# A change to a kernel

A Trainium2 kernel in raw Bass. Each change is traced through the code before it is run; then its result is given, and at the end why.

## The inputs

From the reference program:

~~~python
kernel_name = 'mk_xattn_ffn_d4_seqx_r8_9af2fc'
~~~

The reference program's inputs, by name, type and shape:

~~~text
x: float32 [16, 256, 128]
ctx_512: float32 [16, 1601, 64]
L0_xattn_Wk: float32 [128, 128]
L0_xattn_bk: float32 [128]
L0_xattn_Wq: float32 [128, 128]
L0_xattn_bq: float32 [128]
L0_xattn_Wv: float32 [128, 128]
L0_xattn_bv: float32 [128]
L0_xattn_Wck: float32 [64, 128]
L0_xattn_bck: float32 [128]
L0_xattn_Wcq: float32 [128, 128]
L0_xattn_bcq: float32 [128]
L0_xattn_Wcv: float32 [64, 128]
L0_xattn_bcv: float32 [128]
L0_xattn_Wp: float32 [128, 128]
L0_xattn_bp: float32 [128]
L0_ffn_hasher_w: float32 [32, 128]
L0_ffn_keys: float32 [32, 32]
L0_ffn_values_down: float32 [32, 128, 32]
L0_ffn_values_up: float32 [32, 32, 128]
L0_ffn_scale: float32 [1]
L1_xattn_Wq: float32 [128, 128]
L1_xattn_Wkv: float32 [256, 64]
L1_xattn_Wo: float32 [128, 128]
L1_ffn_w1: float32 [512, 128]
L1_ffn_conv_w: float32 [512, 1, 3]
L1_ffn_conv_b: float32 [512]
L1_ffn_w2: float32 [128, 512]
L2_xattn_ln1_g: float32 [128]
L2_xattn_ln1_b: float32 [128]
L2_xattn_ln2_g: float32 [128]
L2_xattn_ln2_b: float32 [128]
L2_xattn_a1_wq: float32 [16, 128, 32]
L2_xattn_a1_wk: float32 [16, 128, 32]
L2_xattn_a1_wv: float32 [16, 128, 32]
L2_xattn_a1_li1_w: float32 [512, 128]
L2_xattn_a1_li1_b: float32 [128]
L2_xattn_a1_lnx_g: float32 [128]
L2_xattn_a1_lnx_b: float32 [128]
L2_xattn_a1_lny_g: float32 [128]
L2_xattn_a1_lny_b: float32 [128]
L2_xattn_a1_ln3_g: float32 [128]
L2_xattn_a1_ln3_b: float32 [128]
L2_xattn_a1_li2_w: float32 [128, 512]
L2_xattn_a1_li2_b: float32 [512]
L2_xattn_a1_li3_w: float32 [512, 128]
L2_xattn_a1_li3_b: float32 [128]
L2_xattn_a2_wq: float32 [16, 128, 32]
L2_xattn_a2_wk: float32 [16, 64, 32]
L2_xattn_a2_wv: float32 [16, 64, 32]
L2_xattn_a2_li1_w: float32 [512, 128]
L2_xattn_a2_li1_b: float32 [128]
L2_xattn_a2_lnx_g: float32 [128]
L2_xattn_a2_lnx_b: float32 [128]
L2_xattn_a2_lny_g: float32 [64]
L2_xattn_a2_lny_b: float32 [64]
L2_xattn_a2_ln3_g: float32 [128]
L2_xattn_a2_ln3_b: float32 [128]
L2_xattn_a2_li2_w: float32 [128, 512]
L2_xattn_a2_li2_b: float32 [512]
L2_xattn_a2_li3_w: float32 [512, 128]
L2_xattn_a2_li3_b: float32 [128]
L2_ffn_Wg: float32 [8, 128]
L2_ffn_ln_scale: float32 [8, 128]
L2_ffn_ln_bias: float32 [8, 128]
L2_ffn_W1: float32 [8, 128, 32]
L2_ffn_b1: float32 [8, 32]
L2_ffn_W2: float32 [8, 32, 128]
L2_ffn_b2: float32 [8, 128]
L3_xattn_Wq: float32 [128, 128]
L3_xattn_bq: float32 [128]
L3_xattn_Wk: float32 [64, 128]
L3_xattn_bk: float32 [128]
L3_xattn_Wv: float32 [64, 128]
L3_xattn_bv: float32 [128]
L3_xattn_Wo: float32 [128, 128]
L3_xattn_bo: float32 [128]
L3_ffn_Wg: float32 [16, 128]
L3_ffn_We_gate: float32 [16, 64, 128]
L3_ffn_We_up: float32 [16, 64, 128]
L3_ffn_We_down: float32 [16, 128, 64]
L3_ffn_Ws_gate: float32 [256, 128]
L3_ffn_Ws_up: float32 [256, 128]
L3_ffn_Ws_down: float32 [128, 256]
L3_ffn_Wsg: float32 [1, 128]
~~~

## The kernel

This version passes the check below. Parts that the changes do not touch are left out, as marked.

~~~python
from contextlib import ExitStack
import concourse.bass as bass
from concourse import mybir
F32 = mybir.dt.float32
BF16 = mybir.dt.bfloat16
U32 = mybir.dt.uint32
ALU = mybir.AluOpType
ACT = mybir.ActivationFunctionType
AX = mybir.AxisListType
P = 128
BATCH, TOK, C, CC, NKEY = 16, 256, 128, 64, 1601
HEADS = 16
QUADS = HEADS // 4
QT = TOK // P
FTOK = 512
FT = FTOK // P
FSTEPS = BATCH * TOK // FTOK
EPS = 1e-5
K_PART = (0, 0, 0, 1, 1, 2)
# ... lines 20 to 26 stand in the diff
    n = (nk + 511) // 512
    cuts = [nk * i // n for i in range(n + 1)]
    return [(cuts[i], cuts[i + 1] - cuts[i]) for i in range(n)]
class Sems:
    def __init__(self, nc, ctx, stage, names):
        self.work = {n: ctx.enter_context(nc.semaphore(f"{stage}_{n}")) for n in names + ["iter_done"]}
# ... lines 33 to 61 left out
def load_weights(nc, ctx, stage, pairs, prepare=None):
    s_w = ctx.enter_context(nc.semaphore(f"{stage}_weights"))
    s_c = ctx.enter_context(nc.semaphore(f"{stage}_constants"))
    with nc.Block() as block:
        @block.sync
        def _(sp):
# ... lines 68 to 72 left out
        def _(pool):
# ... lines 74 to 76 left out
def ln_stats(dve, S, L, tiles, rows=None):
    for t, x in enumerate(tiles):
        ins = dve.bn_stats(L.st[0:x.shape[0], t, :], x)
    L.chain(ins)
    for t, x in enumerate(tiles):
        ins = dve.bn_aggr(L.mv[0:x.shape[0], t, :], L.st[0:x.shape[0], t, :])
    ins.then_inc(S["ln_var"], 1)
    L.count += 1
    dve.wait_ge(S["ln_rstd"], L.count)
def ln_apply(dve, L, t, out, x):
    n = x.shape[0]
    return dve.tensor_scalar(out, x, L.mv[0:n, t, 0:1], L.rs[0:n, t, 0:1], ALU.subtract, ALU.mult)
def ln_rstd(pool, S, L, k, nt):
# ... lines 90 to 92 left out
    pool.tensor_tensor(L.rs[:, 0:nt, :], L.ve[:, 0:nt, :], L.mh[:, 0:nt, :], ALU.pow).then_inc(S["ln_rstd"], 1)
LN_SEMS = ["ln_var", "ln_eps", "ln_rstd"]
class LnMem:
    def __init__(self, sb, n):
        self.n = n
        self.st = sb("ln_st", [P, n, 6])
# ... lines 99 to 105 left out
    def begin(self, chain):
        self.chain, self.count = chain, 0
class Source:
    def __init__(self, nk, mask, idx0, unit0, quad0):
        self.nk, self.mask = nk, mask
        self.tiles, self.chunks = key_tiles(nk), key_chunks(nk)
        self.T = len(self.tiles)
        self.NU = QT * 4 * len(self.chunks)
        self.idx0, self.unit0, self.quad0 = idx0, unit0, quad0
    def unit(self, k):
        nc_ = len(self.chunks)
        return k // (4 * nc_), k // nc_ % 4, k % nc_
class Core:
    def __init__(self, G, sb, scale, bufs):
        self.S4, self.bank, self.ident = G.S4, G.bank, G.ident
        self.scale = scale
        self.probs = sb("probs", [P, bufs, 4 * TOK])
        self.unit_max = sb("unit_max", [P, QT, 4, 4])
        self.negmax = sb("negmax", [P, QT, 4])
        self.negmax_row = sb("negmax_row", [4, 2, TOK], BF16)
PIECES = 4
class Ev:
    def __init__(self, kind, s=None, g=0, t=0, i=0, k=0, nxt=False, job=None, src=0, j=0, c=0, part=0, quad=0, r=0):
# ... lines 129 to 213 stand in the diff
    for e in plan:
        if e.kind == "pv":
            quad = sources.index(e.s) * QUADS + e.g
            e.taken = len(taken)
            e.pv = pv_of[e.i] = len(pv_of) + 1
            e.masked = masked_of.get(e.i)
            e.emptied = emptied.get((e.batch - 1, quad))
            if e.t == e.s.T - 1:
                taken[e.batch, quad] = len(taken) + 1
        if e.kind == "unit":
            a = e.s.row_tile(e.k)
            e.u, e.last = u, e.r == 1
            e.of_row = by_row[a]
            by_row[a] += 1
            u += 1
        if e.kind in SIDE8:
# ... lines 230 to 241 stand in the diff
            turned_at[q] = n
            q += 1
        if e.kind == "row":
            e.q = turns[e.s, e.g, e.batch]
# ... lines 246 to 258 stand in the diff
        super().__init__(nk, mask, 0, 0, 0)
        self.full = nk // 512
        self.chunks = [(512 * c, min(512, nk - 512 * c)) for c in range((nk + 511) // 512)]
        self.NU = QT * 4
        self.UNITS = QT * 4 * self.full + 2
    def row_tile(self, k):
        return k % 2
    def unit8(self, k):
        if self.full and k >= QT * 4 * self.full:
            return None, None, k % 2, self.full
        j, rest = k // 2 % 2, k // 4
        return rest % QT, j, k % 2, rest // QT
def attention8(nc, G, stage, x_in, x_out, w, with_self):
    sources = [Source8(NKEY, None)] + [Source8(TOK, "causal")] * with_self
    ns = len(sources)
    cross = sources[0]
# ... lines 275 to 277 left out
    W = KW + ns * TOK
# ... lines 279 to 282 left out
    with ExitStack() as ctx:
        sb = Mem(nc, ctx, stage)
        A = Core(G, sb, 8 ** -0.5, BUFS8)
        unit_max = sb("unit_max2", [P, 2, QT, 4, 4])
        x_sb = [sb(f"x{p}", [P, QT, C]) for p in range(2)]
        ctxT = [sb(f"ctxT{p}", [CC, NKEY]) for p in range(2)]
        x_res, res = sb("x_res", [P, QT, C]), sb("res", [P, QT, C])
        xn = sb("xn", [P, QT, C])
# ... lines 291 to 293 left out
        stack = [sb(f"stack{p}", [P, HEADS // 2, W], BF16) for p in range(2)]
        v_sb = [[sb(f"v_sb{i}{p}", [P, s.T, HEADS, V8]) for i, s in enumerate(sources)] for p in range(2)]
# ... lines 296 to 302 left out
        L = LnMem(sb, QT)
# ... lines 304 to 310 left out
        wq, wk = ([turned[f"{n}_{x}"] for x in "cs"[0:ns]] for n in ("wq", "wk"))
        wv, bq, bk, bv = ([W_sb[f"{n}_{x}"] for x in "cs"[0:ns]] for n in ("wv", "bq", "bk", "bv"))
        score_bank = [G.S4[:, 0, 0, :], G.S4[:, 0, 1, :], G.S4[:, 1, 0, :]]
        max_bank = [G.S4[:, 1, 1, :], G.bank[2][:, :], G.bank[3][:, :]]
        out_bank, side_bank = G.bank[0], G.bank[1]
        S = Sems(nc, ctx, stage, ["ones_in", "ahead_in", "x_res_in", "ln_done", "side_ps", "side_done", "part0", "left",
                                  "part1", "part2", "parts_out", "stacked_first", "stacked_rest", "max_in0", "max_in1", "max_scores0", "max_scores1",
                                  "max_taken", "max_rows", "scores0", "scores1", "probs", "masked", "pv", "heads_out",
                                  "x_out", "dve_own"] + LN_SEMS)
# ... lines 320 to 329 left out
        with nc.Block() as block:
            @block.tensor
            def _(pe):
# ... lines 333 to 340 left out
            def _(dve):
# ... lines 342 to 353 left out
        def rows(a, depth):
            return slice(64 * a, 64 * a + depth)
        def keys_of(s, qt, c):
            c0, n = s.chunks[c]
# ... lines 358 to 366 left out
        def quad_of(e):
            return idx(e) * QUADS + e.g
        def is_tail(e):
            return e.s is cross and e.s.unit8(e.k)[0] is None
# ... lines 371 to 377 stand in the diff
                eng.wait_ge(S["parts_out"], 16 * outs * made)
            eng.tensor_copy(parts[:, 0, c], qk[:, c]).then_inc(S["part0"], 1)
# ... lines 380 to 385 left out
        plan, n_turns = schedule8(sources)
        steps_in = sum(s.T for s in sources) * QUADS
        outs = SLOTS * (2 + with_self)
        def program_sync(sp):
            for held in stack:
                for a in range(2):
                    sp.dma_start(held[64 * a + 48:64 * a + 64, :, 0:KW],
# ... lines 393 to 402 stand in the diff
                        sp.wait_ge(S["stacked_first"], 32 * made)
                        sp.wait_ge(S["stacked_rest"], 96 * made)
                    for slot in range(SLOTS):
                        if K_PART[slot] == e.part:
                            sp.dma_start(stack_dram[slot][:, 0:NKEY], parts[:, e.part, 0:NKEY]).then_inc(S["parts_out"], 16)
                if e.kind == "write_q":
                    sp.wait_ge(S[f"part{e.part}"], n_pieces * (made + 1))
                    for slot in range(SLOTS):
                        if Q_PART[slot] == e.part:
                            sp.dma_start(stack_dram[slot][:, KW:W], parts[:, e.part, KW:W]).then_inc(S["parts_out"], 16)
# ... lines 413 to 441 stand in the diff
                    if e.k == 0:
                        pe.wait_ge(S["stacked_rest" if e.g else "stacked_first"], (96 if e.g else 32) * (e.batch + 1))
                    if e.u >= 3:
                        pe.wait_ge(S["max_taken"], e.u - 2)
                    qt, j, a, c = e.s.unit8(e.k)
                    bank, c0 = max_bank[e.u % 3], q_col[idx(e)]
# ... lines 448 to 455 left out
                    else:
                        k0, n = keys_of(e.s, qt, c)
# ... lines 458 to 461 left out
                if e.kind == "scores":
                    k0, n = e.s.tiles[e.t]
                    k0 += k_col[idx(e)]
                    if e.i >= 1:
                        pe.wait_ge(S["probs"], 2 * e.i - 1)
                    if e.turn is not None:
                        pe.wait_ge(S[f"max_in{e.turn % 2}"], rows_in(e.turn))
                    q0, c0 = first_query(e.s, e.t), q_col[idx(e)]
# ... lines 470 to 477 stand in the diff
                    n, held = e.s.tiles[e.t][1], e.i % BUFS8
                    v = v_sb[b][idx(e)]
                    if e.s.mask:
                        pe.wait_ge(S["masked"], e.masked)
                    else:
                        pe.wait_ge(S["probs"], 2 * e.i + 2)
                    if e.t == 0 and e.taken >= 1:
                        pe.wait_ge(S["heads_out"], e.taken)
                    q0 = first_query(e.s, e.t)
# ... lines 487 to 491 left out
                    ins.then_inc(S["pv"], 1)
                if e.kind in SIDE8:
                    if e.n >= 1:
                        pe.wait_ge(S["side_done"], e.n)
                    if e.kind == "turn":
                        pe.wait_ge(S["max_rows"], e.q + 1)
                        for qt in range(QT):
                            ins = pe.transpose(side_bank[0:4, qt * P:(qt + 1) * P], A.negmax[:, qt, :], A.ident[:, :])
                    if e.kind == "k_cross":
# ... lines 501 to 511 stand in the diff
                        for t in range(QT):
                            ins = pe.transpose(side_bank[:, t * P:(t + 1) * P], xn[:, t, :], A.ident[:, :])
# ... lines 514 to 522 left out
                    if e.kind == "quad_out":
                        pe.wait_ge(S["heads_out"], e.taken)
# ... lines 525 to 532 left out
                                            start=True, stop=True)
                    ins.then_inc(S["side_ps"], 1)
# ... lines 535 to 562 stand in the diff
                            act.wait_ge(S[f"max_in{e.q % 2}"], rows_in(e.q - 2))
                        ins = act.activation(A.negmax_row[0:4, e.q % 2, :], side_bank[0:4, 0:TOK], ACT.Copy)
                    if e.kind == "k_cross":
                        if e.c == 0 and made >= 1:
                            act.wait_ge(S["part2"], n_pieces * made)
                        c = piece(e.c)
                        n = c.stop - c.start
                        ins = act.activation(qk[:, c], side_bank[:, 0:n], ACT.Identity, bias=bk[0][:, 0:1])
# ... lines 571 to 577 stand in the diff
                    if e.kind == "heads_turned":
                        ins = act.activation(attnT[:, :], side_bank[:, 0:TOK], ACT.Copy)
                    if e.kind == "q":
                        for i in range(ns):
                            ins = act.activation(qk[:, q_col[i]:q_col[i] + TOK], side_bank[:, i * TOK:(i + 1) * TOK],
                                                 ACT.Identity, bias=bq[i][:, 0:1])
# ... lines 584 to 597 stand in the diff
                    dve.wait_ge(S[f"max_scores{a}"], e.of_row + 1)
                    if is_tail(e):
                        ins = dve.tensor_reduce(unit_max[:, e.g % 2, :, 2 * a:2 * a + 2, c],
                                                bank[:, 0:4 * tail_keys].rearrange("p (t j n) -> p t j n", t=QT, j=2), AX.X, ALU.max)
                    elif e.s.mask == "causal":
# ... lines 603 to 605 left out
                        ins = dve.tensor_tensor_reduce(junk[:, e.u % 2, 0:n], bank[:, 0:n], G.past[:, qt, 0:n], 1.0, -3.0e38,
                                                       ALU.add, ALU.max, unit_max[:, e.g % 2, qt, 2 * a + j, c:c + 1])
                    else:
                        ins = dve.tensor_reduce(unit_max[:, e.g % 2, qt, 2 * a + j, c:c + 1], bank[:, 0:e.s.chunks[c][1]], AX.X, ALU.max)
                    ins.then_inc(S["max_taken"], 1)
                    if e.last:
                        dve.wait_ge(S["max_taken"], e.u + 1)
                        dve.tensor_reduce(A.negmax[:, :, :], unit_max[:, e.g % 2, :, :, 0:len(e.s.chunks)], AX.X, ALU.max,
                                          negate=True).then_inc(S["max_rows"], 1)
                if e.kind == "split" and made == 0:
                    split(dve, e)
                if e.kind == "ln_stats":
# ... lines 618 to 624 stand in the diff
                    ins.then_inc(S["ln_var"], 1)
# ... lines 626 to 634 stand in the diff
                    chain(dve.reciprocal(inv[:, :, :, :], got[:, :, :, 8:9]))
                    out = attn[:, :, 32 * g:32 * g + 32].rearrange("p t (h d) -> p h t d", d=8)
                    to = out if i == 0 else more[:, :, :, :]
                    ins = dve.tensor_tensor(to, got[:, :, :, 0:8], inv[:, :, :, 0:1].to_broadcast([P, 4, QT, 8]), ALU.mult)
                    if i:
                        chain(ins)
# ... lines 641 to 650 stand in the diff
                    dve.wait_ge(S["side_ps"], e.n + 1)
                    ins = dve.tensor_tensor(res[:, :, :].rearrange("p t c -> p (t c)"), side_bank[:, 0:TOK],
                                            x_res[:, :, :].rearrange("p t c -> p (t c)"), ALU.add)
                    ins.then_inc(S["side_done"], 1)
# ... lines 655 to 661 stand in the diff
                    if s.mask:
                        pool.wait_ge(S["probs"], 2 * i + 2)
                        q0 = first_query(s, e.t)
                        some = A.probs[0:n, b, :].rearrange("p (h q) -> p h q", q=TOK)[:, :, q0:q0 + P]
                        pool.affine_select(out=some, in_=some, pattern=[[0, 4], [1, P]], compare_op=ALU.is_ge, fill=0.0,
                                           base=q0 - k0, channel_multiplier=-1).then_inc(S["masked"], 1)
                        pool.wait_ge(S["masked"], e.masked)
                if e.kind == "ln_rstd":
                    ln_rstd(pool, S, L, made, QT)
                    pool.wait_ge(S["ln_rstd"], made + 1)
# ... lines 672 to 674 left out
        with nc.Block() as block:
            @block.sync
            def _(sp):
                program_sync(sp)
            @block.tensor
            def _(pe):
                program_pe(pe)
            @block.scalar
            def _(act):
                program_act(act)
            @block.vector
            def _(dve):
                program_dve(dve)
            @block.gpsimd
            def _(pool):
# ... lines 690 to 700 left out
        self.own = own
        self.pairs = [(t, min(t + 2, self.T)) for t in range(0, self.T, 2)]
        self.chunks = [(512 * c, min(512, nk - 512 * c)) for c in range((nk + 511) // 512)]
        self.full = nk // 512
        self.NU = 4 if own else QT * 4 * self.full + 4
# ... lines 706 to 711 left out
def segment32(s, cur):
    with_tail, with_core, with_next, with_ahead = cur >= 1, 0 <= cur < BATCH, 0 <= cur + 1 < BATCH, cur + 2 < BATCH
    steps = [(g, j) for g in range(QUADS) for j in range(len(s.pairs))]
    n_steps, per_quad = len(steps), len(s.pairs)
    at, units_at = {}, {}
    def put(i, slot, kind, **k):
        at.setdefault((i, slot), []).append(Ev(kind, **k))
    def prepare(i, slot, nxt, kind, **k):
        ahead = i < 0
# ... lines 721 to 724 left out
    if s.own:
# ... lines 726 to 729 left out
        for g in range(QUADS):
            step, late = (g + 1) % QUADS, g == QUADS - 1
            prepare(step, 2, not late, "qk", g=g)
            step, late = (g + 2) % QUADS, g >= QUADS - 2
# ... lines 734 to 739 left out
    else:
# ... lines 741 to 750 left out
        for quad in range(1, QUADS + 1):
            g, base, nxt = quad % QUADS, per_quad * (quad - 1), quad == QUADS
# ... lines 753 to 763 left out
    plan, zero = [Ev("begin")], cur * n_steps
    last = max([n_steps - 1] * with_core + [LAG32 - 1] * with_tail + [i for i, _ in at] + list(units_at))
    for i in range(last + 1):
        units, k = units_at.get(i, []), i - LAG32
# ... lines 768 to 770 left out
        if not s.own and by_part[0] and not any(e.kind in SIDE32 for e in at.get((i - 1, 2), []) + at.get((i, 0), [])):
            by_part[0][0].lent = True
        plan += at.get((i, 0), []) + by_part[0]
        pv = with_core and 0 <= k < n_steps - LAG32 or with_tail and -LAG32 <= k < 0
# ... lines 775 to 791 left out
        e.cur = cur
        e.batch = cur
        if e.kind in AHEAD32 and not (s.own and e.kind == "x_turned"):
# ... lines 795 to 799 left out
        elif e.kind in ("pv", "sums", "take", "norm"):
            e.batch = e.i // n_steps
    return plan
def schedule32(s):
    plan = [e for cur in range(-2, BATCH + 1) for e in segment32(s, cur)]
    n = u = casts = takes = 0
    used, uses = [0, 0, 0], [0, 0, 0]
    side, cast, rows, summed, added = {}, {}, {}, {}, {}
# ... lines 808 to 812 left out
        if e.kind in SIDE32:
# ... lines 814 to 825 left out
        if e.kind in ("q", "k"):
# ... lines 827 to 855 left out
        if e.kind in ("take", "norm"):
            e.takes = takes
    return plan
def heads32(nc, G, stage, x_in, x1_out, x_out, w, own):
    nk, cy = (TOK, C) if own else (NKEY, CC)
    s = Source32(nk, own)
    T = s.T
    sets = 2 if own else 1
    scale = D32 ** -0.5
    tail_keys = nk - 512 * s.full
    with ExitStack() as ctx:
        sb = Mem(nc, ctx, stage)
        x_sb = [sb(f"x{p}", [P, QT, C]) for p in range(2)]
        x_res, res = sb("x_res", [P, QT, C]), sb("res", [P, QT, C])
# ... lines 870 to 880 left out
        v_sb = sb("v_sb", [P, 2, T, HEADS * D32])
        unit_max = sb("unit_max", [P, 2, QT, 4, 4])
        negmax = sb("negmax", [P, 2, QT, P])
        negmax_row = sb("negmax_row", [P, sets, QUADS, TOK], BF16)
        probs = sb("probs", [P, BUFS32, 4, 2, TOK])
# ... lines 886 to 895 left out
        L = LnMem(sb, QT if own else T + QT)
        score_bank = [G.S4[:, h // 2, h % 2, :] for h in range(4)]
        out_bank, side_bank, max_bank = G.bank[0], G.bank[1], G.bank[2:4] + G.bank[1:2]
        n_tiles = T + QT
        ln_piece = [range(n_tiles * j // LN_PIECES, n_tiles * (j + 1) // LN_PIECES) for j in range(LN_PIECES)]
        S = Sems(nc, ctx, stage, ["x_in", "ctx_in", "ahead_in0", "ahead_in1", "x_res_in", "x1", "x1_out", "ln_stats", "ln_done", "side_ps",
                                  "side_done", "cast", "max_scores0", "max_scores1", "max_scores2", "max_taken", "max_rows", "scores0",
                                  "scores1", "scores2", "scores3", "probs", "added", "kept", "sums", "heads_out", "normed",
                                  "x_out", "dve_own", "ln_minus", "ln_shift"] + LN_SEMS)
# ... lines 905 to 917 left out
        def rows(h):
            return slice(D32 * h, D32 * h + D32)
# ... lines 920 to 934 left out
        def load(sp, b, p, sem):
            sp.dma_start(x_sb[p][:, :, :], x_in[b].rearrange("(t p) c -> p t c", p=P)).then_inc(S[sem], 16)
# ... lines 937 to 941 left out
        plan = schedule32(s)
        def program_sync(sp):
            load(sp, 0, 0, "x_in")
            for e in plan:
                prev, then = e.cur - 1, e.cur + 3
                if e.kind == "begin":
                    if prev >= 0:
                        if own:
                            sp.wait_ge(S["x1_out"], 16 * (prev + 1))
                        sp.dma_start(x_res[:, :, :], (x1_out if own else x_in)[prev].rearrange("(t p) c -> p t c", p=P)
                                     ).then_inc(S["x_res_in"], 16)
                    if then < BATCH:
                        if own and e.cur >= -1:
                            sp.wait_ge(S["x1"], e.cur + 2)
                        elif e.after:
                            sp.wait_ge(S["side_ps"], e.after)
# ... lines 958 to 961 left out
                if e.kind == "proj":
                    sp.wait_ge(S["side_done"], e.n + 1)
                    sp.dma_start(x_out[e.batch].rearrange("(t p) c -> p t c", p=P), res[:, :, :]).then_inc(S["x_out"], 16)
            if own:
                sp.wait_ge(S["x1_out"], 16 * BATCH)
            sp.wait_ge(S["x_out"], 16 * BATCH)
            S.next_iteration(sp)
        def program_pe(pe):
            for e in plan:
# ... lines 971 to 989 left out
                if e.kind == "scores":
                    if e.i >= 1:
                        pe.wait_ge(S["probs"], 4 * e.i)
# ... lines 993 to 1311 left out
        ins = pe.transpose(bank[0:tile.shape[1], t * P:(t + 1) * P], tile, ident[:, :])
# ... lines 1313 to 1328 left out
def mlp32(nc, G, stage, xo_in, skip_in, add_in, out, w, last_ln):
    KH = w["li2_w"].shape[1] // P
    AHEAD = 3
    with ExitStack() as ctx:
        sb = Mem(nc, ctx, stage)
# ... lines 1334 to 1337 left out
        xn, total, res = ([sb(f"{n}{j}", [P, FT, C]) for j in range(2)] for n in ("xn", "total", "res"))
        nT = [sb(f"nT{j}", [C, FTOK]) for j in range(2)]
        hT = sb("hT", [P, 6, FTOK])
        L, LO = LnMem(sb, FT), LnMem(Mem(nc, ctx, f"{stage}_out"), FT)
        S = Sems(nc, ctx, stage, [f"{n}_in{j}" for n in ("xo", "skip", "add") for j in range(AHEAD)]
                 + ["xn", "xnT_ps", "nT", "h_ps", "h", "down", "base", "total", "res", "x_out0", "x_out1", "dve_own", "pool_own",
                    "out_var", "out_eps", "out_rstd"] + LN_SEMS)
# ... lines 1345 to 1349 left out
        plan = mlp_plan(KH, last_ln)
# ... lines 1351 to 1511 left out
def experts(nc, G, stage, x_in, out, w, kind):
    K_TOP = {"hash": 4, "top1": 1, "shared": 2}[kind]
    E = {"hash": 32, "top1": 8, "shared": 16}[kind]
    EG = E + (kind == "shared")
# ... lines 1516 to 1519 left out
    with ExitStack() as ctx:
        sb = Mem(nc, ctx, stage)
# ... lines 1522 to 1529 left out
        res = [sb(f"res{j}", [P, FT, C]) for j in range(2)]
# ... lines 1531 to 1539 left out
        total, inv, sig = (sb(n, [P, FT, 1]) for n in ("total", "inv", "sig"))
        term = sb("term", [P, FT, K_TOP, E])
        gates, rest = sb("gates", [P, FT, EG]), sb("rest", [P, FT, EG])
# ... lines 1543 to 1546 left out
        L = LnMem(sb, FT)
        S = Sems(nc, ctx, stage, ["x_in0", "x_in1", "x_in2", "x_in3", "z", "xh", "xz", "zT_ps", "zT", "xhT_ps", "xhT", "hash_ps",
                                  "hash", "logits_ps", "logits", "best", "weight", "gates", "parts", "gT_ps", "gT", "up_ps",
                                  "act", "h", "down", "res", "x_out0", "x_out1", "dve_own", "pool_own"] + LN_SEMS)
# ... lines 1551 to 1576 left out
        plan = expert_plan(kind, NH)
# ... lines 1578 to 1720 left out
                            ins = dve.scalar_tensor_tensor(out=flat(res[i % 2][:, :, :]), in0=banks[1], scalar=W_sb["scale"][:, 0:1],
                                                           in1=flat(x[i % 4][:, :, :]), op0=ALU.mult, op1=ALU.add)
# ... lines 1723 to 1830 left out
def bit_ffn(nc, G, stage, x_in, out, w):
# ... lines 1832 to 1834 left out
    PER_B = TOK // P
    AHEAD = 5
    with ExitStack() as ctx:
        sb = Mem(nc, ctx, stage)
# ... lines 1839 to 1841 left out
        z, res = ([sb(f"{n}{j}", [P, FT, C]) for j in range(2)] for n in ("z", "res"))
        top, unit, per = (sb(n, [P, FT, 1]) for n in ("top", "unit", "per"))
# ... lines 1844 to 1860 left out
        L = LnMem(sb, FT)
        S = Sems(nc, ctx, stage, [f"x_in{j}" for j in range(AHEAD)]
                 + ["z", "zq", "zT_ps", "zT", "cv_ps", "s", "top", "units", "whole", "q", "qT_ps", "qT", "y_ps", "res", "x_out0",
                    "x_out1", "dve_own"] + LN_SEMS)
# ... lines 1865 to 1928 left out
        plan = bit_plan()
# ... lines 1930 to 2062 left out
                        dve.tensor_scalar(s_per[i % 2][:, :, :], s_step[:, :, :], wper[:, 1:2], None, ALU.mult).then_inc(S["units"], 1)
# ... lines 2064 to 2102 left out
def program(nc, d, out):
    with ExitStack() as ctx:
        G = Globals()
        G.S4 = ctx.enter_context(nc.psum_tensor("scores_ps", [P, 2, 2, 512], F32))
        G.bank = [ctx.enter_context(nc.psum_tensor(f"bank{i}", [P, 512], F32)) for i in range(4)]
        sb = Mem(nc, ctx, "shared")
        G.ident = sb("ident", [P, P])
        G.spread32 = sb("spread32", [97, 97])
        G.past = sb("past", [P, QT, TOK])
        load_weights(nc, ctx, "shared", [(G.ident[:, :], d["ident"]),
                                         (G.spread32[:, :], d["spread32"]), (G.past[:, :, :], d["past"])])
        G.ctxT, G.ctx = d["ctxT"], d["ctx_512"]
        G.row_of = d["row_of"]
# ... lines 2116 to 2151 left out
        for part in range(3):
# ... lines 2153 to 2203 left out
~~~

## The check

Each version is built for the chip and then run in the instruction-level simulator with its race detector on. The run must end, and the outputs must be finite and agree with the reference within bounds. A version can fail by a data race, a semaphore race, a deadlock, NaN or inf, wrong values, a read of memory that it has not written, or a refusal by the build. The simulator fills memory that was never written with NaN and refuses most reads of bytes that still belong to an earlier tile.

## Change 1, to the kernel above

~~~diff
--- before.py
+++ after.py
@@ -20,7 +20,6 @@
 Q_PART = (0, 1, 2, 0, 1, 0)
 SLOTS = len(K_PART)
 V8 = 9
-LAG8 = 3
 def key_tiles(nk):
     return [(t * P, min(P, nk - t * P)) for t in range((nk + P - 1) // P)]
 def key_chunks(nk):
@@ -129,85 +128,112 @@
         self.kind, self.s, self.g, self.t, self.i, self.k, self.nxt = kind, s, g, t, i, k, nxt
         self.job, self.src, self.j, self.c, self.part, self.quad, self.r = job, src, j, c, part, quad, r
         self.lent = False
-SPACE8 = 4
+SPACE8 = 6
 BUFS8 = 4
-TAIL_OF8 = {False: {"quad_out": 6, "heads_turned": 8, "proj": 10}, True: {"heads_turned": 9, "proj": 11}}
 SIDE8 = ("turn", "k_cross", "v_cross", "x_turned", "q", "k_own", "v_own", "quad_out", "heads_turned", "proj")
-def segment8(sources, cur):
-    with_tail, with_core, with_next = cur >= 1, 0 <= cur < BATCH, cur + 1 < BATCH
+def plan8(sources):
     cross, own = sources[0], sources[1:]
     steps = [(s, g, t) for s in sources for g in range(QUADS) for t in range(s.T)]
     end = len(steps)
-    at, units_at = {}, {}
-    def put(n, kind, **k):
-        at.setdefault(n, []).append(Ev(kind, **k))
-    windows = [(cross, 1, False, -SPACE8, cross.T - SPACE8)]
-    for g in range(2, QUADS):
-        windows.append((cross, g, False, cross.T * (g - 1) - SPACE8, cross.T * g - SPACE8))
-    free = cross.T * (QUADS - 1) - SPACE8
-    for s in own:
-        for g in range(QUADS):
-            windows.append((s, g, False, free, free + s.T))
-            free += s.T
-    windows.append((cross, 0, True, free, end - SPACE8))
-    for s, g, nxt, start, stop in windows:
-        n_units = cross.UNITS if s is cross else s.NU
-        for k in range(n_units):
-            n = start + k * (stop - start) // n_units
-            ahead = n < 0
-            if (with_next if ahead or nxt else with_core):
-                units_at.setdefault(n + end * ahead, []).append(
-                    Ev("unit", s=s, g=g, k=k, nxt=nxt or ahead, r=int(k == n_units - 1)))
-        if with_next if nxt else with_core:
-            put(stop, "turn", s=s, g=g, nxt=nxt)
-            put(stop + 1, "row", s=s, g=g, nxt=nxt)
-    if with_next:
+    total = BATCH * end
+    at, units_at, taken = {}, {}, {}
+    def put(n, place, kind, b, **k):
+        e = Ev(kind, **k)
+        e.batch = b
+        at.setdefault((n // 2 * 2, place), []).append(e)
+        return e
+    def evac(n, place, e):
+        done = put(n, place, "evac", e.batch)
+        done.job = e
+    def first(n, kind, b, **k):
+        e = put(n, "first", kind, b, **k)
+        evac(n, "first", e)
+    def last(n, kind, b, **k):
+        n += n % 2
+        while n in taken:
+            n += 2
+        taken[n] = kind
+        e = put(n, "last", kind, b, **k)
+        evac(n + 2, "late", e)
+        return n
+    for b in range(BATCH):
+        base = b * end
+        windows = [(cross, g, base + cross.T * (g - 1) - SPACE8, base + cross.T * g - SPACE8) for g in range(QUADS)]
+        windows[0] = (cross, 0, base - SPACE8 - cross.T, base - SPACE8)
+        free = base + cross.T * (QUADS - 1) - SPACE8
+        for s in own:
+            for g in range(QUADS):
+                windows.append((s, g, free, free + s.T))
+                free += s.T
+        for s, g, start, stop in windows:
+            n_units = cross.UNITS if s is cross else s.NU
+            for k in range(n_units):
+                e = Ev("unit", s=s, g=g, k=k, r=int(k == n_units - 1))
+                e.batch = b
+                units_at.setdefault(start + k * (stop - start) // n_units, []).append(e)
+            n = last(stop, "turn", b, s=s, g=g)
+            put(n + 2, "late", "row", b, s=s, g=g)
+    for b in range(BATCH):
+        ahead, base = (b - 1) * end, b * end
         for c in range(len(cross.chunks)):
-            put(2 * c, "k_cross", c=c)
-            put(2 * c + 1, "split", j=c)
-        put(1, "ln_stats")
-        put(2, "ln_rstd")
-        put(4, "ln_apply")
-        put(5, "x_turned")
-        put(7, "q")
+            first(ahead + 2 * c, "k_cross", b, c=c)
+            put(ahead + 2 * c, "rest", "split", b, j=c)
+        put(ahead, "rest", "ln_stats", b)
+        put(ahead, "rest", "ln_rstd", b)
+        put(ahead + 2, "rest", "ln_apply", b)
+        n = last(ahead + 4, "x_turned", b)
+        n = last(n + 2, "q", b)
         if own:
-            put(8, "k_own")
-        put(9, "split", j=len(cross.chunks))
+            n = last(n + 2, "k_own", b)
+        put(n + 2, "rest", "split", b, j=len(cross.chunks))
         for part in range(3):
-            put(10, "write_k", part=part)
+            put(n + 2, "rest", "write_k", b, part=part)
         for part in range(3):
-            put(11, "write_q", part=part)
-        put(12, "stack")
+            put(n + 2, "rest", "write_q", b, part=part)
+        put(n + 2, "rest", "stack", b)
         for j in range((cross.T + 3) // 4):
-            put(12 + 2 * j, "v_cross", j=j)
+            first(ahead + 10 + 2 * j, "v_cross", b, j=j)
         if own:
-            put(20, "v_own")
-    for quad in range(QUADS * len(sources)):
-        done = sum(s.T for s in sources for g in range(QUADS) if sources.index(s) * QUADS + g <= quad)
-        n = done + LAG8 + 2
-        late = n >= end
-        if with_tail if late else with_core:
-            put(TAIL_OF8[False]["quad_out"] if late and not own else n - late * end, "quad_out", quad=quad, nxt=late)
-    if with_tail:
-        for job in ("heads_turned", "proj"):
-            put(TAIL_OF8[bool(own)][job], job)
-    plan = [Ev("begin")]
-    for n in range(max([end - 1] * with_core + [LAG8 - 1] + list(at) + list(units_at)) + 1):
-        units = units_at.get(n, [])
-        if with_core and n < end:
-            plan.append(Ev("scores", s=steps[n][0], g=steps[n][1], t=steps[n][2], i=cur * end + n))
-        plan += units[0:2]
-        i = n - LAG8
-        if with_core and LAG8 <= n < end or with_tail and n < LAG8:
-            plan.append(Ev("pv", s=steps[i][0], g=steps[i][1], t=steps[i][2], i=cur * end + i, nxt=i < 0))
-        plan += units[2:] + at.get(n, [])
-    for e in plan:
-        e.cur = cur
-        e.batch = cur - 1 if e.kind in ("pv", "quad_out") and e.nxt else cur + 1 if e.nxt else cur
+            last(ahead + 18, "v_own", b)
+        done = base
+        n = base
+        for quad in range(QUADS * len(sources)):
+            done += sources[quad // QUADS].T
+            n = last(max(n + 2, done - done % 2 + 2 * (done % 2 == 0)), "quad_out", b, quad=quad)
+        put(base + end, "rest", "x_res", b)
+        n = last(n + 4, "heads_turned", b)
+        last(n + 2, "proj", b)
+    plan, gone = [], 0
+    for n0 in range(-end, max(n for n, _ in at) + 2, 2):
+        core = 0 <= n0 < total
+        for half in range(2):
+            n = n0 + half
+            if core:
+                s, g, t = steps[n % end]
+                halves = [Ev("exp", s=s, g=g, t=t, i=n, part=a) for a in range(2)]
+                plan.append(Ev("scores", s=s, g=g, t=t, i=n))
+                plan[-1].batch = halves[0].batch = halves[1].batch = n // end
+            plan += units_at.get(n, [])
+            if core:
+                plan.append(halves[0])
+            if half == 0:
+                plan += at.get((n0, "late"), [])
+            if core:
+                plan.append(halves[1])
+            if half == 0:
+                plan += at.get((n0, "first"), [])
+        if 0 <= n0 <= total:
+            upto = n0 + int(n0 < total and steps[n0 % end][2] == steps[n0 % end][0].T - 1)
+            for i in range(gone, upto):
+                s, g, t = steps[i % end]
+                plan.append(Ev("pv", s=s, g=g, t=t, i=i))
+                plan[-1].batch = i // end
+            gone = max(gone, upto)
+        plan += at.get((n0, "rest"), []) + at.get((n0, "last"), [])
     return plan
 def schedule8(sources):
     cross = sources[0]
-    plan = [e for cur in range(-1, BATCH + 1) for e in segment8(sources, cur)]
+    plan = plan8(sources)
     turns, projected, n, u, q, masked = {}, {}, 0, 0, 0, 0
     by_row = [0, 0]
     pv_of, taken, turned_at, masked_of, emptied = {}, {}, {}, {}, {}
@@ -230,12 +256,12 @@
             e.n = n
             n += 1
             if e.kind in ("k_cross", "q", "k_own"):
-                projected[e.cur, e.c if e.kind == "k_cross" else len(cross.chunks)] = n
+                projected[e.batch, e.c if e.kind == "k_cross" else len(cross.chunks)] = n
             if e.kind == "quad_out":
                 e.taken = taken[e.batch, e.quad]
                 emptied[e.batch, e.quad] = n
         if e.kind == "split":
-            e.after = projected[e.cur, e.j]
+            e.after = projected[e.batch, e.j]
         if e.kind == "turn":
             e.q = q
             turns[e.s, e.g, e.batch] = q
@@ -246,13 +272,14 @@
             e.after = turned_at[e.q]
         if e.kind == "scores":
             e.turn = turns[e.s, e.g, e.batch] if e.t == 0 else None
-            e.free = pv_of.get(e.i - BUFS8)
             if e.s.mask:
                 masked += 1
                 e.masked = masked_of[e.i] = masked
+        if e.kind == "exp":
+            e.free = pv_of.get(e.i - BUFS8)
     for e in plan:
         if e.kind == "stack":
-            e.after_row = turns.get((cross, 2, e.cur))
+            e.after_row = turns.get((cross, 2, e.batch - 1))
     return plan, q
 class Source8(Source):
     def __init__(self, nk, mask):
@@ -371,7 +398,7 @@
         def by_pair(m):
             return m.rearrange("p (j q) -> p j q", q=TOK)
         def split(eng, e):
-            made = e.cur + 1
+            made = e.batch
             c, k = piece(e.j), n_pieces * made + e.j + 1
             eng.wait_ge(S["side_done"], e.after)
             if e.j == 0 and made >= 1:
@@ -393,10 +420,10 @@
                                  ones_k[:, :].rearrange("p (j n) -> p j n", j=1).to_broadcast([16, HEADS // 2, KW])
                                  ).then_inc(S["ones_in"], 16)
             for e in plan:
-                p, made = e.cur % 2, e.cur + 1
-                prev, ahead = e.cur - 1, e.cur + 2
-                if e.kind == "begin" and prev >= 0:
-                    sp.dma_start(x_res[:, :, :], x_in[prev].rearrange("(t p) c -> p t c", p=P)).then_inc(S["x_res_in"], 16)
+                made, ahead = e.batch, e.batch + 1
+                p, to = made % 2, ahead % 2
+                if e.kind == "x_res":
+                    sp.dma_start(x_res[:, :, :], x_in[e.batch].rearrange("(t p) c -> p t c", p=P)).then_inc(S["x_res_in"], 16)
                 if e.kind == "write_k":
                     sp.wait_ge(S[f"part{e.part}"], n_pieces * (made + 1) - 1)
                     if e.part == 0 and made >= 1:
@@ -413,29 +440,29 @@
                         if with_self and K_PART[slot] == e.part:
                             sp.dma_start(stack_dram[slot][:, NKEY:KW], parts[:, e.part, NKEY:KW]).then_inc(S["parts_out"], 16)
                     if e.part == 2 and ahead < BATCH:
-                        sp.dma_start(ctxT[p][:, :], G.ctxT[ahead]).then_inc(S["ahead_in"], 16)
-                        sp.dma_start(x_sb[p][:, :, :], x_in[ahead].rearrange("(t p) c -> p t c", p=P)).then_inc(S["ahead_in"], 16)
+                        sp.dma_start(ctxT[to][:, :], G.ctxT[ahead]).then_inc(S["ahead_in"], 16)
+                        sp.dma_start(x_sb[to][:, :, :], x_in[ahead].rearrange("(t p) c -> p t c", p=P)).then_inc(S["ahead_in"], 16)
                 if e.kind == "stack":
                     sp.wait_ge(S["parts_out"], 16 * outs * (made + 1))
-                    if e.cur >= 1:
-                        sp.wait_ge(S["probs"], 2 * steps_in * e.cur)
+                    if made >= 2:
+                        sp.wait_ge(S["probs"], 2 * steps_in * (made - 1))
                     for g in range(QUADS):
                         if g == QUADS // 2 and e.after_row is not None:
                             sp.wait_ge(S[f"max_in{e.after_row % 2}"], rows_in(e.after_row))
                         for a in range(2):
-                            sp.dma_start(stack[1 - p][64 * a:64 * a + 48, 2 * g:2 * g + 2, :],
+                            sp.dma_start(stack[p][64 * a:64 * a + 48, 2 * g:2 * g + 2, :],
                                          stack_dram.rearrange("s (d j a) n -> a (s d) j n", j=8, a=2)[a][:, 2 * g:2 * g + 2, :]
                                          ).then_inc(S["stacked_rest" if g else "stacked_first"], 16)
                 if e.kind == "proj":
                     sp.wait_ge(S["side_done"], e.n + 1)
-                    sp.dma_start(x_out[prev].rearrange("(t p) c -> p t c", p=P), res[:, :, :]).then_inc(S["x_out"], 16)
+                    sp.dma_start(x_out[e.batch].rearrange("(t p) c -> p t c", p=P), res[:, :, :]).then_inc(S["x_out"], 16)
             for k in range(2):
                 sp.wait_ge(S[f"max_in{k}"], rows_in(n_turns - 1 - (n_turns - 1 - k) % 2))
             sp.wait_ge(S["x_out"], 16 * BATCH)
             S.next_iteration(sp)
         def program_pe(pe):
             for e in plan:
-                p, b, made = e.cur % 2, e.batch % 2, e.cur + 1
+                b, made = e.batch % 2, e.batch
                 if e.kind == "unit":
                     if e.u == 0:
                         pe.wait_ge(S["ones_in"], 64)
@@ -470,8 +497,8 @@
                     for j in range(2):
                         for a in range(2):
                             ins = pe.matmul(score_bank[(2 * e.i + a) % 3][0:n, j * TOK + q0:(j + 1) * TOK],
-                                            stack[p][rows(a, 64), 2 * e.g + j, k0:k0 + n],
-                                            stack[p][rows(a, 64), 2 * e.g + j, c0 + q0:c0 + TOK], start=True, stop=True)
+                                            stack[b][rows(a, 64), 2 * e.g + j, k0:k0 + n],
+                                            stack[b][rows(a, 64), 2 * e.g + j, c0 + q0:c0 + TOK], start=True, stop=True)
                             if j == 1:
                                 ins.then_inc(S[f"scores{a}"], 1)
                 if e.kind == "pv":
@@ -501,11 +528,11 @@
                         if made >= 1:
                             pe.wait_ge(S["ahead_in"], 32 * made)
                         c0, n = cross.chunks[e.c]
-                        ins = pe.matmul(side_bank[:, 0:n], wk[0][:, :], ctxT[1 - p][:, c0:c0 + n], start=True, stop=True)
+                        ins = pe.matmul(side_bank[:, 0:n], wk[0][:, :], ctxT[b][:, c0:c0 + n], start=True, stop=True)
                     if e.kind == "v_cross":
                         for t in range(4 * e.j, min(4 * e.j + 4, cross.T)):
                             k0, n = cross.tiles[t]
-                            ins = pe.matmul(side_bank[0:n, t % 4 * P:(t % 4 + 1) * P], ctxT[1 - p][:, k0:k0 + n], wv[0][:, :],
+                            ins = pe.matmul(side_bank[0:n, t % 4 * P:(t % 4 + 1) * P], ctxT[b][:, k0:k0 + n], wv[0][:, :],
                                             start=True, stop=True)
                     if e.kind == "x_turned":
                         pe.wait_ge(S["ln_done"], made + 1)
@@ -535,28 +562,28 @@
             S.end_iteration(pe, "pe")
         def program_act(act):
             for e in plan:
-                p, made = e.cur % 2, e.cur + 1
+                p, made = e.batch % 2, e.batch
                 if e.kind == "row":
                     act.wait_ge(S["side_done"], e.after)
                     c0 = q_col[idx(e)]
-                    act.dma_start(stack[e.batch % 2][63:P:64, 2 * e.g:2 * e.g + 2, c0:c0 + TOK],
+                    act.dma_start(stack[p][63:P:64, 2 * e.g:2 * e.g + 2, c0:c0 + TOK],
                                   A.negmax_row[0:4, e.q % 2, :]).then_inc(S[f"max_in{e.q % 2}"], 16)
-                if e.kind == "scores":
-                    n, b = e.s.tiles[e.t][1], e.i % BUFS8
-                    if e.free:
+                if e.kind == "exp":
+                    n, b, a = e.s.tiles[e.t][1], e.i % BUFS8, e.part
+                    if e.free and a == 0:
                         act.wait_ge(S["pv"], e.free)
                     q0 = first_query(e.s, e.t)
-                    for a in range(2):
-                        act.wait_ge(S[f"scores{a}"], e.i + 1)
-                        act.activation(by_pair(A.probs[0:n, b, a * 512:(a + 1) * 512])[:, :, q0:TOK],
-                                       by_pair(score_bank[(2 * e.i + a) % 3][0:n, :])[:, :, q0:TOK],
-                                       ACT.Exp, scale=A.scale).then_inc(S["probs"], 1)
+                    act.wait_ge(S[f"scores{a}"], e.i + 1)
+                    act.activation(by_pair(A.probs[0:n, b, a * 512:(a + 1) * 512])[:, :, q0:TOK],
+                                   by_pair(score_bank[(2 * e.i + a) % 3][0:n, :])[:, :, q0:TOK],
+                                   ACT.Exp, scale=A.scale).then_inc(S["probs"], 1)
                 if e.kind == "pv" and e.t == e.s.T - 1:
                     act.wait_ge(S["pv"], e.pv)
                     if e.emptied:
                         act.wait_ge(S["side_ps"], e.emptied)
                     act.activation(out_sb[:, quad_of(e), :], out_bank[:, 0:TOK], ACT.Copy).then_inc(S["heads_out"], 1)
-                if e.kind in SIDE8 and e.kind not in ("quad_out", "proj"):
+                if e.kind == "evac" and e.job.kind not in ("quad_out", "proj"):
+                    e = e.job
                     act.wait_ge(S["side_ps"], e.n + 1)
                     if e.kind == "turn":
                         if e.q >= 2:
@@ -571,7 +598,7 @@
                     if e.kind == "v_cross":
                         t0, t1 = 4 * e.j, min(4 * e.j + 4, cross.T)
                         n = cross.tiles[t1 - 1][1]
-                        ins = act.activation(v_sb[1 - p][0][0:n, t0:t1, :, 0:8].rearrange("p t h d -> p (t h) d"),
+                        ins = act.activation(v_sb[p][0][0:n, t0:t1, :, 0:8].rearrange("p t h d -> p (t h) d"),
                                              side_bank[0:n, 0:(t1 - t0) * P].rearrange("p (k d) -> p k d", d=8), ACT.Copy)
                     if e.kind == "x_turned":
                         ins = act.activation(xnT[:, :], side_bank[:, 0:TOK], ACT.Copy)
@@ -584,14 +611,14 @@
                     if e.kind == "k_own":
                         ins = act.activation(qk[:, NKEY:KW], side_bank[:, 0:TOK], ACT.Identity, bias=bk[1][:, 0:1])
                     if e.kind == "v_own":
-                        ins = act.activation(v_sb[1 - p][1][:, :, :, 0:8].rearrange("p t h d -> p (t h) d"),
+                        ins = act.activation(v_sb[p][1][:, :, :, 0:8].rearrange("p t h d -> p (t h) d"),
                                              side_bank[:, 0:TOK].rearrange("p (k d) -> p k d", d=8), ACT.Copy)
                     ins.then_inc(S["side_done"], 1)
             S.end_iteration(act, "act")
         def program_dve(dve):
             chain = Chain(dve, S["dve_own"])
             for e in plan:
-                p, made, prev = e.cur % 2, e.cur + 1, e.cur - 1
+                p, made = e.batch % 2, e.batch
                 if e.kind == "unit":
                     qt, j, a, c = e.s.unit8(e.k)
                     bank = max_bank[e.u % 3]
@@ -618,7 +645,7 @@
                     if made >= 1:
                         dve.wait_ge(S["ahead_in"], 32 * made)
                     for t in range(QT):
-                        ins = dve.bn_stats(L.st[:, t, :], x_sb[1 - p][:, t, :])
+                        ins = dve.bn_stats(L.st[:, t, :], x_sb[p][:, t, :])
                     chain(ins)
                     for t in range(QT):
                         ins = dve.bn_aggr(L.mv[:, t, :], L.st[:, t, :])
@@ -626,9 +653,10 @@
                 if e.kind == "ln_apply":
                     dve.wait_ge(S["ln_rstd"], made + 1)
                     for t in range(QT):
-                        ins = ln_apply(dve, L, t, xn[:, t, :], x_sb[1 - p][:, t, :])
+                        ins = ln_apply(dve, L, t, xn[:, t, :], x_sb[p][:, t, :])
                     ins.then_inc(S["ln_done"], 1)
-                if e.kind == "quad_out":
+                if e.kind == "evac" and e.job.kind == "quad_out":
+                    e = e.job
                     i, g = e.quad // QUADS, e.quad % QUADS
                     dve.wait_ge(S["side_ps"], e.n + 1)
                     got = side_bank[:, 0:TOK].rearrange("p (t h k) -> p h t k", t=QT, h=4)
@@ -641,10 +669,11 @@
                         ins = dve.tensor_tensor(out, out, more[:, :, :, :], ALU.add)
                     ins.then_inc(S["side_done"], 1)
                     dve.wait_ge(S["side_done"], e.n + 1)
-                if e.kind == "proj":
-                    dve.wait_ge(S["x_res_in"], 16 * (prev + 1))
-                    if prev >= 1:
-                        dve.wait_ge(S["x_out"], 16 * prev)
+                if e.kind == "evac" and e.job.kind == "proj":
+                    e = e.job
+                    dve.wait_ge(S["x_res_in"], 16 * (made + 1))
+                    if made >= 1:
+                        dve.wait_ge(S["x_out"], 16 * made)
                     for t in range(QT):
                         ins = dve.tensor_tensor(x_res[:, t, :], x_res[:, t, :], W_sb["b_out"][:, :], ALU.add)
                     chain(ins)
@@ -655,7 +684,7 @@
             S.end_iteration(dve, "dve")
         def program_pool(pool):
             for e in plan:
-                made = e.cur + 1
+                made = e.batch
                 if e.kind == "scores":
                     s, b, i = e.s, e.i % BUFS8, e.i
                     k0, n = s.tiles[e.t]
~~~

### Trace

**Step 1. Hunks in order.**
- `LAG8` and `TAIL_OF8` go; `SPACE8` goes from 4 to 6.
- `segment8` becomes `plan8`, in pairs of steps with places "late", "first", "rest" and "last". This reorders the uses of `side_bank`, `out_bank`, `max_bank` and `A.negmax`, and adds "exp", "evac" and "x_res" events.
- `schedule8`: `projected` and `after_row` are keyed by batch; `free` moves to "exp".
- Sync: `p` is the parity of `e.batch`; x_res, ctxT, x_sb and stack are re-indexed.
- PE: `stack[b]`, `ctxT[b]`.
- ACT: exp is split into halves; evacuation runs at "evac".
- DVE: `x_sb[p]`; quad_out and proj run at "evac".
- Pool: `made = e.batch`.

**Step 2. Sizes.** NKEY = 1601 gives `cross.T` = 13 and four chunks. Without self-attention `end` = 52; with it each own source has T = 2 and `end` = 60. Both are even, so pairs line up with batches. The calls of `attention8` are left out; `[Source8(TOK, "causal")] * with_self` and the own branches show the self form exists.

**Step 3. Score banks.** The bank is `(2 * e.i + a) % 3`, and PE waits `probs` at `2 * e.i - 1`. For i = 2, a = 1 the index is 5; its previous user was index 2 (i = 1, a = 0), whose exp is the third increment, and the wait is 3. For a = 0, index 4 follows index 1, the second increment. Halves run on ACT in order 0, 1, so the counts are unchanged. `probs` slots: half 0 waits `e.free`, the pv of i-4, and half 1 follows it on the same queue.

**Step 4. Side bank.** A "first" job is evacuated after exp half 1 or half 0 of the same pair; a "last" job at `n + 2`, place "late". PE waits `side_done` at `e.n`, numbered in plan order. A last(4) job is evacuated late in pair 6, before pair 6's "first". `taken` keeps one last job per pair, so evacuations stay in order, quad_out and proj on DVE included.

**Step 5. Can a turn come too late for its scores?** Cross g = 1: the window is -6 to 7, so the turn is at pair 8 and the row at 10, while scores start at 13. g = 2: turn 20, row 22, scores 26. g = 3: stop 33, turn 34, row 36, scores 39. Next g = 0: stop 54, row 56, scores 60. All turns are placed before any other last job, so none slides. Own rows end at 44, with scores from 52. The rows precede the dependent exps on ACT, so no deadlock arises here.

**Step 6. Does a turn still come before the next overwrite of `A.negmax`?** There is one buffer, `self.negmax = sb("negmax", [P, QT, 4])`. The writer is DVE at the last unit: `dve.tensor_reduce(A.negmax[:, :, :], ...)` incrementing `max_rows`. The reader is PE at "turn": `pe.transpose(side_bank[0:4, ...], A.negmax[:, qt, :], ...)` after `max_rows` reaches `e.q + 1`. DVE takes no wait on `side_ps` before the write; the only waits printed are `max_scores` and `max_taken`. So protection rests on PE issuing the turn before the next window's last unit.

Cross windows take 13 steps with 26 units, so the next last unit comes about 13 steps later. That holds.

**Step 7. The own windows.** They are 33–35, 35–37, 37–39 and 39–41, with `s.NU` = 8. Unit k sits at `start + k * 2 // 8`: k 0–3 at the first step, k 4–7 at the second.
- own g = 2: last unit at step 38, stop 39, `last` rounds to 40. The turn is therefore emitted in pair 40's "last", after the units of steps 40 and 41.
- own g = 3: units at 39 and 40; its last unit is at step 40, before the turn of g = 2.

In the old plan the turn stood at step 39 itself, after only units k 0–3 of g = 3. The new order lets DVE write g = 3's maximum into `A.negmax` before or while PE reads g = 2's.

**Step 8. Does some other wait order them?** Let U be the last unit of g = 3. Between it and the turn, PE issues next batch's cross g = 0 units k = 0 and 1 at step 41 (26 units over 13 steps), that is U+1 and U+2. The wait `max_taken >= e.u - 2` for U+2 is U, which covers units 0 to U-1 only. The negmax write follows unit U on DVE, so it is not covered. `max_rows >= e.q + 1` is met by g = 2's own reduction. `side_done` comes from ACT evacuations here: the previous turn is evacuated late in pair 40. Quad_outs sit at 12, 28 and, after sliding past 38, 40 and 42, at 44, so no DVE evacuation intervenes. Scores and pv wait on `probs`, `masked`, `heads_out` and `max_in`, none of which depends on that reduction. Nothing printed orders the DVE write and the PE read. In the last batch the U+1 and U+2 units do not exist either.

**Step 9. The neighbouring turns.** Cross g = 3 at pair 34 and own g = 0 at 36 are likewise issued after the following window's last unit (34 and 36). There four more units follow, the fourth waiting `max_taken` U+2, which a DVE instruction after the negmax write supplies. Those reads are ordered, but take the wrong quad's maximum. A row maximum subtracted before exp cancels in the normalisation by the ones column (`got[:, :, :, 8:9]`), so values may survive; the printed input shapes do not settle it. Lines 603 to 605, in the causal branch, are left out; what shows there is the reduction into `unit_max`, and the verdict rests on the printed waits.

**Step 10. Remaining places.** x_turned, q and k_own start at 4, 6, 10 or slide to about 18, with stack near 20; own batch units start at 41. quad_out at 12 follows pv 12, since `upto` is 13 when the tile is the last. x_res is reloaded after the previous proj on the sync queue, which waited `side_done`. `stack[p]`, `ctxT[b]` and `v_sb[p]` keep the former parity, because `made` was `cur + 1` for the prepared batch.

**Step 11. Weighing.** The Trainium skill's architecture page states that engines run independently and order themselves only through semaphores. The single `A.negmax` is written by DVE for own g = 3 and read by PE for own g = 2 with no wait between, in every batch with self-attention, and no deadlock was found to precede it. A data race is forecast; a wrong maximum that happens to cancel ranks behind it.

Verdict before the run: it fails with a data race (chance of passing: 14 in 100).

### Result

The version failed with a data race.

~~~text
RaceCondition: Single-core race (core 0)
WRITE(a0_negmax) without proper synchronization with prior op READ(a0_negmax) which is PE instruction #561, but this WRITE is only synchronized with PE instructions through #550.
Prior Instruction I-1681 :  PE Matmult wait:S[a0_max_rows]>=7 out=[dt.float32@bank1_set:[[512, 4], [1, 128]]] in=[dt.float32@shared_ident_set:[[128, 128], [1, 128]], dt.float32@a0_negmax_set:[[8, 128], [1, 4]]] start_tensor_calc=True stop_tensor_calc=True is_transpose=True tile_size=(128, 32) tile_position=(0, 0) 
Current Instruction I-23987 : DVE TensorReduce wait:S[a0_max_taken]>=136 out=[dt.float32@a0_negmax_set:[[8, 128], [1, 8]]] in=[dt.float32@a0_unit_max2_set+32:[[64, 128], [4, 8], [1, 1]]] op=AluOpType.max axis=AxisListType.X negate=True  update:S[a0_max_rows]++1
~~~

## Trying a fix

Steps 7 and 8 found this fault: `a0_max_rows` >= 7 marks the PE turn of own g = 2, and `a0_max_taken` >= 136 marks DVE's reduction for own g = 3. A repair needs two maximum slots; `e.g % 2` alternates over consecutive windows, also curing step 9's wrong-quad reads.

~~~diff
--- before.py
+++ after.py
@@ -312,4 +312,5 @@
         A = Core(G, sb, 8 ** -0.5, BUFS8)
         unit_max = sb("unit_max2", [P, 2, QT, 4, 4])
+        negmax2 = sb("negmax2", [P, 2, QT, 4])
         x_sb = [sb(f"x{p}", [P, QT, C]) for p in range(2)]
         ctxT = [sb(f"ctxT{p}", [CC, NKEY]) for p in range(2)]
@@ -524,5 +525,5 @@
                         pe.wait_ge(S["max_rows"], e.q + 1)
                         for qt in range(QT):
-                            ins = pe.transpose(side_bank[0:4, qt * P:(qt + 1) * P], A.negmax[:, qt, :], A.ident[:, :])
+                            ins = pe.transpose(side_bank[0:4, qt * P:(qt + 1) * P], negmax2[:, e.g % 2, qt, :], A.ident[:, :])
                     if e.kind == "k_cross":
                         if made >= 1:
@@ -638,5 +639,5 @@
                     if e.last:
                         dve.wait_ge(S["max_taken"], e.u + 1)
-                        dve.tensor_reduce(A.negmax[:, :, :], unit_max[:, e.g % 2, :, :, 0:len(e.s.chunks)], AX.X, ALU.max,
+                        dve.tensor_reduce(negmax2[:, e.g % 2, :, :], unit_max[:, e.g % 2, :, :, 0:len(e.s.chunks)], AX.X, ALU.max,
                                           negate=True).then_inc(S["max_rows"], 1)
                 if e.kind == "split" and made == 0:
~~~

A slot is rewritten two windows later. Own g = 1, for instance, is turned in pair 38, before own g = 3's last unit at step 40, whose `max_scores` wait orders the DVE write after that read. Later turns have at least as much room, and no semaphore count changes. The new tensor takes 64 bytes per partition. A fault elsewhere in the reordered plan, hidden until now, is the main remaining risk; a pass is the likelier outcome. Chance of passing: 80 in 100.

The patched version passed the check.

The run confirms that two slots end the race; the patched version was not run on a chip. The patch cures the fault and keeps the new plan, without a further wait. A pass within bounds does not prove step 9's wrong-quad reads mended: that follows from the code, where each slot is rewritten two windows later. `self.negmax` in `Core` is now unused by the printed lines and could go if no left-out line uses it. Two slots are not the only repair: one buffer would also do if each turn came before the next window's last unit, as in the passing kernel.

## Why change 1 failed

The deciding rule is in the Trainium skill's architecture page: engines meet only through semaphores, and unsynchronised access to the same memory is a real hazard.

In the passing kernel own g = 2 had its turn at step 41 and own g = 3 its last unit at step 42. PE's queue order put the transpose before the matmuls that DVE waits for. A chip could read a mixed or wrong maximum (not run).

The trace in hindsight. Steps 6 to 8 decided it: one buffer, the turn in pair 40 behind the last unit of step 40, and no wait between. Step 6's "That holds" is too wide: with self-attention the window after cross g = 3 is an own window, whose last unit (step 34) precedes the turn in pair 34, as step 9 itself says.

Step 7 is false in "In the old plan the turn stood at step 39 itself": with the old `SPACE8 = 4`, `free` is 35, own g = 2 runs from 39 to 41, and the turn stood at 41. "after only units k 0–3 of g = 3" holds there.

Step 4's "or half 0" does not fit the code: a "first" job and its evacuation follow half 1 of the pair's first step. Steps 8 and 10 put the first quad_out at 12; with self-attention that is so in batch 0 only. In later batches the previous batch's proj holds pair 12 and the quad_out slides to 14, which does not touch the finding.

Step 9's second fault, turns reading the next quad's maximum, also covers own g = 1 (turn 38, next last unit 38). The failing run stopped without settling its effect on values; the patched version's two slots remove it. Steps 2 and 9 touched left-out lines. Step 2 took from the printed own branches that the self form exists, and the message's count of 136 units, 4 × 26 + 4 × 8, shows that it runs; the message shows that no wait on the lines that step 9 names ordered the write after the read.

To carry over. When a schedule change delays a reader on one engine, check for each buffer that is written again whether the next writer's waits still cover that read, or an instruction that the reader's engine completes after it; start with the shortest windows, where rounding can swap the two.
